# Two-layer graph attention network with segment softmax and gated residual

A Trainium2 kernel in raw Bass, and a series of changes to it. Each change is traced through the code, then its result is given.

Node features stay in `X`, and each layer runs as a series of phases that end with cleared semaphores and an all-engine barrier. `pass_a` works on groups of `GT` edge tiles: the gpsimd engine gathers source rows, the vector engine builds one-hot matrices, the tensor engine transposes them and expands the destination window, and the vector engine writes attention logits into `W`. `edge_softmax` normalises the logits over each destination's edges, and `pass_b` weights the kept rows, multiplies them with one-hot matrices on the tensor engine and adds the results into windows of `SUM`. In the two passes most buffers and PSUM banks rotate over two or four slots, and counting semaphores tested by `done`, `wait` or `wait_ge` order the handovers between engines and transfers. Further phases transpose `SUM` back to rows, apply the gate and the norm, and store `X`.

## The inputs

The reference program's inputs, by name, type and shape:

~~~text
x: float32 [12500, 128]
src: int32 [212500]
dst: int32 [212500]
edge_attr_128: float32 [212500, 128]
L0_gnn_Wq: float32 [128, 128]
L0_gnn_bq: float32 [128]
L0_gnn_Wk: float32 [128, 128]
L0_gnn_bk: float32 [128]
L0_gnn_Wv: float32 [128, 128]
L0_gnn_bv: float32 [128]
L0_gnn_Ws: float32 [128, 128]
L0_gnn_bs: float32 [128]
L0_gnn_Wg: float32 [384, 1]
L0_gnn_bg: float32 [1]
L0_gnn_gamma: float32 [128]
L0_gnn_beta: float32 [128]
L0_gnn_alpha: float32 []
L1_gnn_W_src: float32 [128, 128]
L1_gnn_W_dst: float32 [128, 128]
L1_gnn_W_edge: float32 [128, 128]
L1_gnn_attn_src: float32 [4, 32]
L1_gnn_attn_dst: float32 [4, 32]
L1_gnn_attn_edge: float32 [4, 32]
~~~

## The kernel

This version passes the check below. Parts that the changes do not touch are left out, as marked.

~~~python
from contextlib import ExitStack
import numpy as np
import concourse.bass as bass
from concourse import mybir
from concourse.alu_op_type import AluOpType as ALU
ACT = mybir.ActivationFunctionType
AX = mybir.AxisListType.X
F32 = mybir.dt.float32
I32 = mybir.dt.int32
P = 128
D = 128
H = 4
HD = D // H
GT = 4
CT = P // H
EPS = 1e-5
SLOPE = 0.2
BIG = 1e30
def sizes(n_nodes, n_edges):
    node_tiles = -(-(n_nodes + P + 1) // P)
    node_tiles += node_tiles % 2
    unit = P * P
    return node_tiles, -(-n_edges // unit) * P
def build(nc, A, n_nodes, n_edges):
    NT, ET = sizes(n_nodes, n_edges)
    NP = NT * P
    EP = ET * P
    G = ET // GT
    C = ET // CT
    ST = ET // P
    SL = ST * P
    assert G % 4 == 0 and G >= 12 and ET * H == C * P and C % GT == 0 and NP <= 2 * ET * H and 7 * SL <= NP
    def dram(name, shape):
        return nc.dram_tensor(name, shape, F32, kind="Internal").ap()
# ... lines 35 to 42 left out
    with ExitStack() as ctx:
        def sb(name, shape, dt=F32):
            return ctx.enter_context(nc.sbuf_tensor(name, shape, dt))
        phase_sems = []
        def sem(name):
            phase_sems.append(nc.alloc_semaphore(name=name))
            return phase_sems[-1]
        def phase(program, *args):
            program(*args)
            nc.clear_and_free_semaphores(phase_sems)
            nc.all_engine_barrier()
            phase_sems.clear()
        def sems(name, n):
            return [sem(f"{name}{i}") for i in range(n)]
        X = sb("X", [P, NT, D])
        SUM = sb("SUM", [P, NP])
        W = sb("W", [P, 2 * ET * H])
        W1, W2 = W[:, 0:ET * H], W[:, ET * H:2 * ET * H]
        REL = sb("REL", [P, ET])
        SRC = sb("SRC", [P, ET], I32)
        SCR = sb("SCR", [P, 9472])
        ident = sb("ident", [P, P])
        iota_row = sb("iota_row", [P, P])
        psum = [ctx.enter_context(nc.psum_tensor(f"bank{i}", [P, 512], F32)) for i in range(8)]
        class Carve:
            def __init__(self):
                self.at = 0
            def __call__(self, n):
                self.at += n
                assert self.at <= SCR.shape[1], self.at
                return SCR[:, self.at - n:self.at]
        def chained(eng, s):
            count = [0]
            def link(ins):
                count[0] += 1
                ins.then_inc(s, 1)
                eng.wait_ge(s, count[0])
            return link
        def wait(eng, s, value):
            if not isinstance(value, int) or value > 0:
                eng.wait_ge(s, value)
        def done(eng, s, i, k, each=1):
            n = len(s)
            wait(eng, s[k % n], (i * (4 // n) + k // n + 1) * each)
        def loop(eng, n, body):
            body(0)
            if n > 1:
                with eng.Fori(1, n) as i:
                    body(i)
        def loop_ahead(eng, n, body):
            body(0, False)
            with eng.Fori(1, n - 1) as i:
                body(i, False)
            body(n - 1, True)
        def window_starts(eng, engine, first, i):
            return nc.values_load_multi_w_load_instructions(first[0:1, bass.ds(i * 4 * GT, 4 * GT)], engines=[engine],
                                                            min_val=0, max_val=n_nodes)[1]
        def cols(t, start, n):
            return t[:, bass.ds(start, n)]
        def setup():
# ... lines 103 to 107 left out
            with nc.Block() as block:
                @block.sync
                def _(sp):
                    sp.dma_start(SRC[:, :], A["src_tiles"]).then_inc(s_load, 16)
                    sp.dma_start(dst_i, A["dst_tiles"]).then_inc(s_load, 16)
                    sp.dma_start(first_i, A["tile_first"].partition_broadcast(P)).then_inc(s_load, 16)
                    for c in range(2):
                        ts = slice(c * NT // 2, (c + 1) * NT // 2)
                        sp.dma_start(X[:, ts, :], A["x"].rearrange("(t p) d -> p t d", p=P)[:, ts, :]).then_inc(s_load, 16)
                    sp.wait_ge(s_load, 5 * 16)
                @block.gpsimd
                def _(pool):
                    pool.memset(ident[:, :], 0.0).then_inc(s_const, 1)
                    pool.iota(iota_i, pattern=[[1, P]], base=0, channel_multiplier=0).then_inc(s_iota, 1)
                    pool.wait_ge(s_const, 1)
                    pool.affine_select(out=ident[:, :], in_=ident[:, :], compare_op=ALU.not_equal, fill=1.0,
                                       base=0, pattern=[[-1, P]], channel_multiplier=1).then_inc(s_const, 1)
                @block.vector
                def _(dve):
                    link = chained(dve, s_chain)
                    dve.wait_ge(s_iota, 1)
                    link(nc.vector.tensor_copy(iota_row[:, :], iota_i))
                    dve.wait_ge(s_load, 5 * 16)
                    link(nc.vector.tensor_tensor(REL[:, :], dst_i, first_i, ALU.subtract))
        def moments(link, st, mean, dev, var, s_var):
            link(nc.vector.tensor_tensor(mean, st[:, :, 1], st[:, :, 4], ALU.add))
            link(nc.vector.tensor_scalar(mean, mean, 0.5, None, ALU.mult))
            link(nc.vector.tensor_tensor(dev, st[:, :, 1], st[:, :, 4], ALU.subtract))
            link(nc.vector.tensor_scalar(dev, dev, 0.5, None, ALU.mult))
            link(nc.vector.tensor_tensor(dev, dev, dev, ALU.mult))
            link(nc.vector.tensor_tensor(var, st[:, :, 2], st[:, :, 5], ALU.add))
            link(nc.vector.tensor_scalar(var, var, 1.0 / D, EPS, ALU.mult, ALU.add))
            nc.vector.tensor_tensor(var, var, dev, ALU.add).then_inc(s_var, 1)
# ... lines 141 to 145 left out
                def _(dve):
                    link = chained(dve, s_chain)
                    def step_dve(i):
                        for k in range(2):
                            t = bass.ds(i * 2 + k, 1)
                            nc.vector.bn_stats(st[:, t, :].rearrange("p a k -> p (a k)"),
                                               X[:, t, :].rearrange("p a d -> p (a d)")).then_inc(s_stats, 1)
                    loop(dve, NT // 2, step_dve)
                    dve.wait_ge(s_stats, NT)
                    mean, dev, var = tmp[:, 0:NT], tmp[:, NT:2 * NT], tmp[:, 2 * NT:3 * NT]
                    moments(link, st, mean, dev, var, s_var)
                    dve.wait_ge(s_std, 1)
                    link(nc.vector.reciprocal(scale_out, var))
                    link(nc.vector.scalar_tensor_tensor(shift_out, mean, -1.0, scale_out, ALU.mult, ALU.mult))
                @block.scalar
                def _(act):
                    act.wait_ge(s_var, 1)
                    var = tmp[:, 2 * NT:3 * NT]
                    nc.scalar.activation(var, var, ACT.Sqrt).then_inc(s_std, 1)
        def node_tables(layer):
# ... lines 166 to 189 left out
            with nc.Block() as block:
                @block.sync
                def _(sp):
                    for to, of in loads:
                        sp.dma_start(to, of).then_inc(s_w, 16)
                    def step_sp(i):
                        for s in range(2):
                            wait(sp, s_out[s], i + 1)
                            for to, of in stores(bass.ds((i * 2 + s) * P, P), out[s]):
                                sp.dma_start(to, of).then_inc(s_stored[s], 16)
                    loop(sp, NT // 2, step_sp)
                    for s in range(2):
                        sp.wait_ge(s_stored[s], NT // 2 * each)
                @block.scalar
                def _(act):
                    def step_act(i):
                        for s in range(2):
                            t = i * 2 + s
                            wait(act, s_T[s], i)
                            nc.scalar.activation(h[s], X[:, bass.ds(t, 1), :].rearrange("p a d -> p (a d)"),
                                                 ACT.Relu, bias=cols(shift, t, 1), scale=cols(scale, t, 1)).then_inc(s_h[s], 1)
                        for s in range(2):
                            wait(act, s_T[s], i + 1)
                            wait(act, s_mm[s], i)
                            nc.scalar.copy(hT[s], psum[s][:, 0:D]).then_inc(s_hT[s], 1)
                    loop(act, NT // 2, step_act)
                @block.tensor
                def _(pe):
                    pe.wait_ge(s_w, len(loads) * 16)
                    def step_pe(i):
                        for s in range(2):
                            wait(pe, s_h[s], i + 1)
                            wait(pe, s_hT[s], i)
                            nc.tensor.transpose(psum[s][:, 0:D], h[s], ident[:, :]).then_inc(s_T[s], 1)
                        for s in range(2):
                            wait(pe, s_hT[s], i + 1)
                            wait(pe, s_free[s], i)
                            nc.tensor.matmul(psum[2 + s][:, 0:width], hT[s], weights, start=True, stop=True).then_inc(s_mm[s], 1)
                    loop(pe, NT // 2, step_pe)
                @block.vector
                def _(dve):
                    dve.wait_ge(s_w, len(loads) * 16)
                    def step_dve(i):
                        for s in range(2):
                            bank, o = psum[2 + s], out[s]
                            wait(dve, s_mm[s], i + 1)
                            wait(dve, s_stored[s], i * each)
                            if layer == 0:
                                nc.vector.tensor_tensor(o, bank[:, :], extra, ALU.add).then_inc(s_out[s], 1)
                                wait(dve, s_out[s], i + 1)
                                dve.sem_inc(s_free[s], 1)
                            else:
                                at = X[:, bass.ds(i * 2 + s, 1), :].rearrange("p a d -> p (a d)")
                                nc.vector.tensor_copy(o[:, 0:D], bank[:, 0:D])
                                nc.vector.tensor_tensor(at, at, bank[:, D:2 * D], ALU.add)
                                wait(dve, s_out[1 - s], i + s)
                                nc.vector.tensor_tensor(prod, bank[:, 0:2 * D], extra, ALU.mult).then_inc(s_free[s], 1)
                                wait(dve, s_free[s], i + 1)
                                nc.vector.tensor_reduce(o[:, D:D + 2 * H], prod.rearrange("p (a d) -> p a d", d=HD), AX, ALU.add).then_inc(s_out[s], 1)
                    loop(dve, NT // 2, step_dve)
        def pass_a(layer):
# ... lines 251 to 269 left out
            s_win, s_side = (sems(f"{name}_{x}", 4) for x in ("window", "side"))
            s_hot, s_T, s_hotT, s_log = (sems(f"{name}_{x}", 2) for x in ("onehot", "T", "onehotT", "logits"))
            s_xe = sems(f"{name}_xedge", 4) if layer == 1 else None
            with nc.Block() as block:
                @block.sync
                def _(sp):
                    sp.dma_start(first, A["tile_first"]).then_inc(s_first, 16)
                    if layer == 1:
                        sp.dma_start(w_edge, A["W_edge"]).then_inc(s_prep, 16)
                        sp.wait_ge(s_zero, 1)
                        for h in range(H):
                            sp.dma_start(blockdiag[h * HD:(h + 1) * HD, h:h + 1],
                                         A["attn_edge"][h:h + 1, :].rearrange("a d -> d a")).then_inc(s_prep, 16)
                    sp.wait_ge(s_first, 16)
                    def step_sp(i):
                        starts = window_starts(sp, mybir.EngineType.SP, first, i)
                        for k in range(4):
                            g = i * 4 + k
                            done(sp, s_side, i, k - 4)
                            for j in range(GT):
                                sp.dma_start(window[k][:, j * win:(j + 1) * win], wtable[bass.ds(starts[k * GT + j], P), :]).then_inc(s_win[k], 16)
                            if layer == 1:
                                sp.dma_start(xe[k], A["xe_T"][:, bass.ds(g * GT * P, GT * P)]).then_inc(s_xe[k], 16)
                    loop(sp, G // 4, step_sp)
                @block.scalar
                def _(act):
                    def stage_index(i, k):
                        nc.scalar.copy(index[k % 4], cols(SRC, (i * 4 + k) * GT, GT)).then_inc(s_index[k % 4], 1)
                    for k in range(4):
                        stage_index(0, k)
                    def step_act(i, last):
                        for k in range(4):
                            done(act, s_T, i, k)
                            done(act, s_side, i, k - 2)
                            nc.scalar.copy(onehotT[k % 2], psum[k % 2][:, :]).then_inc(s_hotT[k % 2], 1)
                            done(act, s_got, i, k, 16 * GT)
                            kept = got[k].rearrange("p (t d) -> p t d", t=GT)[:, :, feat:feat + D]
                            to = gathered[bass.ds(i * 4 + k, 1), :, :].rearrange("a p (t d) -> (a p) t d", t=GT)
                            act.dma_start(to, kept).then_inc(s_kept[k], 16)
                            if not last:
                                stage_index(i, k + 4)
                    loop_ahead(act, G // 4, step_act)
                    for k in range(4):
                        act.wait_ge(s_kept[k], G // 4 * 16)
                @block.gpsimd
                def _(pool):
                    nc.gpsimd.memset(turn[:, 0:1], 0.0).then_inc(s_turn, 1)
                    pool.wait_ge(s_turn, 1)
                    def step_pool(i):
                        for k in range(4):
                            wait(pool, s_turn, i * 4 + k + 1)
                            done(pool, s_index, i, k)
                            done(pool, s_used, i, k - 4)
                            done(pool, s_kept, i, k - 4, 16)
                            nc.gpsimd.tensor_tensor(turn[:, 1:2], turn[:, 0:1], turn[:, 0:1], ALU.add).then_inc(s_turn, 1)
                            for j in range(GT):
                                pool.indirect_dma_start(out=got[k][:, j * row:(j + 1) * row], out_offset=None, in_=table,
                                                        in_offset=bass.IndirectOffsetOnAxis(ap=index[k][:, j:j + 1], axis=0)).then_inc(s_got[k], 16)
                    loop(pool, G // 4, step_pool)
                @block.tensor
                def _(pe):
                    if layer == 1:
                        pe.wait_ge(s_prep, 5 * 16)
                        nc.tensor.matmul(psum[4][:, 0:H], w_edge, blockdiag, start=True, stop=True).then_inc(s_w4, 1)
                        pe.wait_ge(s_w4, 2)
                    def transposes(i, k):
                        done(pe, s_hot, i, k)
                        done(pe, s_hotT, i, k - 2)
                        for j in range(GT):
                            last = nc.tensor.transpose(psum[k % 2][:, j * P:(j + 1) * P], onehot[k % 2][:, j * P:(j + 1) * P], ident[:, :])
                        last.then_inc(s_T[k % 2], 1)
                    def side(i, k):
                        done(pe, s_hotT, i, k)
                        done(pe, s_win, i, k, 16 * GT)
                        done(pe, s_used, i, k - 2)
                        bank, s = psum[2 + k % 2], k % 2
                        if layer == 1:
                            done(pe, s_xe, i, k, 16)
                        for j in range(GT):
                            hot = onehotT[s][:, j * P:(j + 1) * P]
                            if layer == 0:
                                last = nc.tensor.matmul(bank[:, j * D:(j + 1) * D], hot, window[k][:, j * D:(j + 1) * D], start=True, stop=True)
                            else:
                                w = window[k][:, j * H:(j + 1) * H]
                                nc.tensor.matmul(bank[:, j * H:(j + 1) * H], hot, w, start=True, stop=True)
                                o = bank[:, (GT + j) * H:(GT + j + 1) * H]
                                nc.tensor.matmul(o, hot, w, start=True, stop=False)
                                last = nc.tensor.matmul(o, xe[k][:, j * P:(j + 1) * P], w4, start=False, stop=True)
                        last.then_inc(s_side[k], 1)
                    transposes(0, 0)
                    def step_pe(i, last):
                        for k in range(4):
                            if not (last and k == 3):
                                transposes(i, k + 1)
                            side(i, k)
                    loop_ahead(pe, G // 4, step_pe)
                @block.vector
                def _(dve):
                    if layer == 1:
                        nc.vector.memset(blockdiag, 0.0).then_inc(s_zero, 1)
                        dve.wait_ge(s_w4, 1)
                        nc.vector.tensor_copy(w4, psum[4][:, 0:H]).then_inc(s_w4, 1)
                    def one_hots(i, k):
                        done(dve, s_T, i, k - 2)
                        rel = cols(REL, (i * 4 + k) * GT, GT).unsqueeze(2).broadcast_to([P, GT, P])
                        nc.vector.tensor_tensor(onehot[k % 2].rearrange("p (t n) -> p t n", t=GT), rel,
                                                iota_row[:, :].unsqueeze(1).broadcast_to([P, GT, P]), ALU.is_equal).then_inc(s_hot[k % 2], 1)
                    def logits(i, k):
                        done(dve, s_side, i, k)
                        done(dve, s_got, i, k, 16 * GT)
                        done(dve, s_log, i, k - 2)
                        rows = got[k].rearrange("p (t d) -> p t d", t=GT)
                        at, bank, w = (i * 4 + k) * GT * H, psum[2 + k % 2], work[k % 2]
                        if layer == 0:
                            nc.vector.tensor_tensor(w.rearrange("p (t d) -> p t d", t=GT), rows[:, :, 0:D],
                                                    bank[:, :].rearrange("p (t d) -> p t d", t=GT), ALU.mult).then_inc(s_used[k], 1)
                            done(dve, s_used, i, k)
                            nc.vector.tensor_reduce(cols(W1, at, GT * H), w.rearrange("p (a d) -> p a d", d=HD), AX, ALU.add).then_inc(s_log[k % 2], 1)
                        else:
                            w1, w2 = w[:, 0:GT * H], w[:, GT * H:2 * GT * H]
                            nc.vector.tensor_copy(w2, bank[:, GT * H:2 * GT * H])
                            nc.vector.tensor_tensor(w1.rearrange("p (t h) -> p t h", t=GT), rows[:, :, D:D + H],
                                                    bank[:, 0:GT * H].rearrange("p (t h) -> p t h", t=GT), ALU.add).then_inc(s_used[k], 1)
                            done(dve, s_used, i, k)
                            nc.vector.scalar_tensor_tensor(cols(W1, at, GT * H), w1, SLOPE, w1, ALU.mult, ALU.max)
                            nc.vector.scalar_tensor_tensor(cols(W2, at, GT * H), w2, SLOPE, w2, ALU.mult, ALU.max).then_inc(s_log[k % 2], 1)
                    one_hots(0, 0)
                    def step_dve(i, last):
                        for k in range(4):
                            if not (last and k == 3):
                                one_hots(i, k + 1)
                            logits(i, k)
                    loop_ahead(dve, G // 4, step_dve)
        def transpose_all(name, src, dst):
            stage = SCR[:, SCR.shape[1] - GT * P:]
            s_stage, s_T, s_copied = (sem(f"{name}_{x}") for x in ("stage", "T", "copied"))
            with nc.Block() as block:
                @block.scalar
                def _(act):
                    def step_act(i):
                        wait(act, s_T, i)
                        nc.scalar.copy(stage, cols(src, i * GT * P, GT * P)).then_inc(s_stage, 1)
                    loop(act, C // GT, step_act)
                @block.tensor
                def _(pe):
                    def step_pe(i):
                        wait(pe, s_stage, i + 1)
                        wait(pe, s_copied, i)
                        for j in range(GT):
                            last = nc.tensor.transpose(psum[0][:, j * P:(j + 1) * P], stage[:, j * P:(j + 1) * P], ident[:, :])
                        last.then_inc(s_T, 1)
                    loop(pe, C // GT, step_pe)
                @block.vector
                def _(dve):
                    def step_dve(i):
                        wait(dve, s_T, i + 1)
                        nc.vector.tensor_copy(cols(dst, i * GT * P, GT * P), psum[0][:, :]).then_inc(s_copied, 1)
                    loop(dve, C // GT, step_dve)
        def edge_softmax(name, W, scale):
            carve = Carve()
            keep_prev, keep_next, head_part, tail_part, cost = (carve(SL) for _ in range(5))
# ... lines 431 to 443 left out
            with nc.Block() as block:
                @block.sync
                def _(sp):
                    line = A["dst_line"]
                    for n, to in ((0, keep_prev), (1, cost), (2, keep_next)):
                        sp.dma_start(to.bitcast(I32), line[n:n + EP].rearrange("(p n) -> p n", p=P)).then_inc(s_idx, 16)
                    sp.dma_start(rows_of(rows_out), rows3).then_inc(s_dma, 16)
                    sp.wait_ge(s_dma, 16)
                    for h in range(H):
                        sp.dma_start(heads[:, h, :].rearrange("p (t e) -> p t e", e=P), heads_of(rows_out, h)).then_inc(s_heads, 16)
                    for h in range(H):
                        sp.wait_ge(s_weights, h + 1)
                        sp.dma_start(heads_of(rows_in, h), heads[:, h, :].rearrange("p (t e) -> p t e", e=P)).then_inc(s_dma, 16)
                    sp.wait_ge(s_dma, (1 + H) * 16)
                    sp.dma_start(rows3, rows_of(rows_in)).then_inc(s_back, 16)
                    sp.wait_ge(s_back, 16)
                @block.vector
                def _(dve):
# ... lines 462 to 480 left out
                    def carries(per_strip, none, op0, op1):
# ... lines 482 to 487 left out
                        v.tensor_tensor_scan(strip_b[0:1, 0:P][:, ::-1], per_strip[0:1, P:2 * P][:, ::-1],
                                             psum[0][0:1, P:2 * P][:, ::-1], none, op0, op1).then_inc(s_strips, 1)
                        dve.wait_ge(s_Tstrips, turns[0] - 1)
                        link(v.tensor_copy(carry, psum[1][:, 0:2]))
# ... lines 492 to 516 left out
                def _(act):
                    for h in range(H):
                        act.wait_ge(s_sub, h + 1)
                        nc.scalar.activation(heads[:, h, :], heads[:, h, :], ACT.Exp, scale=scale).then_inc(s_exp, 1)
                @block.tensor
                def _(pe):
                    for n in range(1 + 2 * H):
                        ends = (flags[:, 0:1], flags[:, 1:2]) if n == 0 else (fwd[:, SL - 1:SL], bwd[:, 0:1])
                        pe.wait_ge(s_ends, n + 1)
                        nc.tensor.transpose(psum[0][0:1, 0:P], ends[0], ident[:, :])
                        nc.tensor.transpose(psum[0][0:1, P:2 * P], ends[1], ident[:, :]).then_inc(s_Tends, 1)
                        if n:
                            pe.wait_ge(s_strips, n)
                            nc.tensor.transpose(psum[1][:, 0:1], strip_f[0:1, 0:P], ident[0:1, 0:1])
                            nc.tensor.transpose(psum[1][:, 1:2], strip_b[0:1, 1:P + 1], ident[0:1, 0:1]).then_inc(s_Tstrips, 1)
            transpose_all(f"{name}_in", rows, W)
        def pass_b(layer):
            name = f"b{layer}"
            carve = Carve()
            kept = [carve(GT * D) for _ in range(4)]
            onehot, msg = ([carve(GT * P) for _ in range(2)] for _ in range(2))
            apart = carve(GT * P)
            if layer == 1:
                xe, total = ([carve(GT * P) for _ in range(n)] for n in (4, 2))
                w_edge_T = carve(D)
            first = carve(ET)[0:1, :].bitcast(I32)
            s_first = sem(f"{name}_first")
            s_kept = sems(f"{name}_kept", 4)
            s_msg = sems(f"{name}_msg", 4)
            s_hot, s_sum = (sems(f"{name}_{x}", 2) for x in ("onehot", "sum"))
            s_add, s_zero, s_apart = (sem(f"{name}_{x}") for x in ("add", "zero", "apart"))
            if layer == 1:
                s_xe, s_he = (sems(f"{name}_{x}", 4) for x in ("xedge", "hedge"))
                s_me, s_total = (sems(f"{name}_{x}", 2) for x in ("msgedge", "total"))
            s_read = s_sum if layer == 0 else s_total
            full = msg if layer == 0 else total
            with nc.Block() as block:
                @block.sync
                def _(sp):
                    sp.dma_start(first, A["tile_first"]).then_inc(s_first, 16)
                    if layer == 1:
                        sp.dma_start(w_edge_T, A["W_edge_T"]).then_inc(s_first, 16)
                    def step_sp(i):
                        for k in range(4):
                            g = i * 4 + k
                            done(sp, s_msg, i, k - 4)
                            sp.dma_start(kept[k], gathered[bass.ds(g, 1), :, :].rearrange("a p n -> (a p) n")).then_inc(s_kept[k], 16)
                            if layer == 1:
                                done(sp, s_he, i, k - 4)
                                sp.dma_start(xe[k], A["xe_T"][:, bass.ds(g * GT * P, GT * P)]).then_inc(s_xe[k], 16)
                    loop(sp, G // 4, step_sp)
                by_head = lambda t: t.rearrange("p (a d) -> p a d", d=HD)
                def weights_of(t, i, k):
                    return cols(t, (i * 4 + k) * GT * H, GT * H).unsqueeze(2).broadcast_to([P, GT * H, HD])
                @block.scalar
                def _(act):
                    def step_act(i):
                        for k in range(4):
                            wait(act, s_apart, 2 * (i * 4 + k))
                            for j in range(GT):
                                last = nc.scalar.activation(apart[:, j * P:(j + 1) * P], iota_row[:, :], ACT.Abs, scale=-1.0,
                                                            bias=cols(REL, (i * 4 + k) * GT + j, 1))
                            last.then_inc(s_apart, 1)
                            act.wait_ge(s_apart, 2 * (i * 4 + k) + 1)
                            done(act, s_sum, i, k - 2)
                            nc.scalar.activation(onehot[k % 2], apart, ACT.Relu, scale=-1.0, bias=1.0).then_inc(s_hot[k % 2], 1)
                            act.wait_ge(s_hot[k % 2], i * 2 + k // 2 + 1)
                            act.sem_inc(s_apart, 1)
                    loop(act, G // 4, step_act)
                @block.gpsimd
                def _(pool):
                    def step_pool(i):
                        for k in range(4):
                            done(pool, s_kept, i, k, 16)
                            done(pool, s_read, i, k - 2)
                            nc.gpsimd.tensor_tensor(by_head(msg[k % 2]), by_head(kept[k]), weights_of(W1, i, k), ALU.mult).then_inc(s_msg[k], 1)
                    loop(pool, G // 4, step_pool)
                @block.tensor
                def _(pe):
                    def edges(i, k):
                        done(pe, s_xe, i, k, 16)
                        done(pe, s_me, i, k - 2)
                        for j in range(GT):
                            last = nc.tensor.matmul(psum[4 + k % 2][:, j * D:(j + 1) * D], xe[k % 4][:, j * P:(j + 1) * P], w_edge_T, start=True, stop=True)
                        last.then_inc(s_he[k % 4], 1)
                    if layer == 1:
                        pe.wait_ge(s_first, 32)
                    if layer == 1:
                        edges(0, 0)
                    def step_pe(i, last_turn):
                        for k in range(4):
                            if layer == 1 and not (last_turn and k == 3):
                                edges(i, k + 1)
                            done(pe, s_hot, i, k)
                            done(pe, s_msg if layer == 0 else s_total, i, k)
                            wait(pe, s_add, (i * 4 + k - 1) * GT)
                            for j in range(GT):
                                last = nc.tensor.matmul(psum[k % 2][:, j * P:(j + 1) * P], full[k % 2][:, j * D:(j + 1) * D],
                                                        onehot[k % 2][:, j * P:(j + 1) * P], start=True, stop=True)
                            last.then_inc(s_sum[k % 2], 1)
                    loop_ahead(pe, G // 4, step_pe)
                @block.vector
                def _(dve):
                    nc.vector.memset(SUM[:, :], 0.0).then_inc(s_zero, 1)
                    dve.wait_ge(s_zero, 1)
                    dve.wait_ge(s_first, 32 if layer == 1 else 16)
                    def edge_messages(i, k):
                        done(dve, s_he, i, k)
                        done(dve, s_sum, i, k - 2)
                        nc.vector.tensor_tensor(by_head(total[k % 2]), by_head(psum[4 + k % 2][:, :]), weights_of(W2, i, k), ALU.mult).then_inc(s_me[k % 2], 1)
                    def all_messages(i, k):
                        done(dve, s_msg, i, k)
                        done(dve, s_me, i, k)
                        nc.vector.tensor_tensor(total[k % 2], total[k % 2], msg[k % 2], ALU.add).then_inc(s_total[k % 2], 1)
                    def add(i, k, j, starts):
                        t = (i * 4 + k) * GT + j
                        wait(dve, s_add, t)
                        w = SUM[:, bass.ds(starts[k * GT + j], P)]
                        nc.vector.tensor_tensor(w, w, psum[k % 2][:, j * P:(j + 1) * P], ALU.add).then_inc(s_add, 1)
                    if layer == 1:
                        edge_messages(0, 0)
                        all_messages(0, 0)
                    def step_dve(i, last):
                        starts = window_starts(dve, mybir.EngineType.DVE, first, i)
                        for k in range(4):
                            ahead = layer == 1 and not (last and k == 3)
                            if ahead:
                                edge_messages(i, k + 1)
                            done(dve, s_sum, i, k)
                            add(i, k, 0, starts)
                            add(i, k, 1, starts)
                            if ahead:
                                all_messages(i, k + 1)
                            add(i, k, 2, starts)
                            add(i, k, 3, starts)
                    loop_ahead(dve, G // 4, step_dve)
        def sums_to_rows(name, onto_x):
            carve = Carve()
            stage = [carve(P) for _ in range(2)]
            s_stage, s_T, s_copied = (sems(f"{name}_{x}", 2) for x in ("stage", "T", "copied"))
            with nc.Block() as block:
                @block.scalar
                def _(act):
                    def step_act(i):
                        for s in range(2):
                            wait(act, s_T[s], i)
                            nc.scalar.copy(stage[s], cols(SUM, (i * 2 + s) * P, P)).then_inc(s_stage[s], 1)
                    loop(act, NT // 2, step_act)
                @block.tensor
                def _(pe):
                    def step_pe(i):
                        for s in range(2):
                            wait(pe, s_stage[s], i + 1)
                            wait(pe, s_copied[s], i)
                            nc.tensor.transpose(psum[s][:, 0:P], stage[s], ident[:, :]).then_inc(s_T[s], 1)
                    loop(pe, NT // 2, step_pe)
                @block.vector
                def _(dve):
                    def step_dve(i):
                        for s in range(2):
                            wait(dve, s_T[s], i + 1)
                            if onto_x:
                                x = X[:, bass.ds(i * 2 + s, 1), :].rearrange("p a d -> p (a d)")
                                nc.vector.tensor_tensor(x, x, psum[s][:, 0:P], ALU.add).then_inc(s_copied[s], 1)
                            else:
                                nc.vector.tensor_copy(cols(SUM, (i * 2 + s) * P, P), psum[s][:, 0:P]).then_inc(s_copied[s], 1)
                    loop(dve, NT // 2, step_dve)
        def gate_and_norm():
# ... lines 685 to 688 left out
            z, dev, var, mean = carve(NT), carve(NT), carve(NT), carve(NT)
            stats = carve(6 * NT)
            alpha, neg_bg = carve(1), carve(1)
            skip = W[:, 0:NP]
            s_load, s_chain, s_z, s_e, s_stats, s_var, s_std = (sem(f"g_{x}") for x in ("load", "chain", "z", "e", "stats", "var", "std"))
            t3 = lambda t: t.rearrange("p (t d) -> p t d", d=D)
            with nc.Block() as block:
                @block.sync
                def _(sp):
                    sp.dma_start(t3(skip), skip_table.rearrange("(t p) d -> p t d", p=P)).then_inc(s_load, 16)
                    for to, of in ((wg, A["Wg"].rearrange("n a -> (n a)")), (gamma, A["gamma"]), (beta, A["beta"]), (alpha, A["alpha"]), (neg_bg, A["bg"])):
                        sp.dma_start(to, of.partition_broadcast(P)).then_inc(s_load, 16)
                    sp.wait_ge(s_load, 6 * 16)
                @block.scalar
                def _(act):
                    act.wait_ge(s_z, 1)
                    nc.scalar.activation(z, z, ACT.Exp, scale=-1.0).then_inc(s_e, 1)
                    act.wait_ge(s_var, 1)
                    nc.scalar.activation(var, var, ACT.Sqrt).then_inc(s_std, 1)
                @block.vector
                def _(dve):
                    link, v = chained(dve, s_chain), nc.vector
                    over = lambda row, n: row.unsqueeze(1).broadcast_to([P, n, D])
                    spread = lambda col, n: col.unsqueeze(2).broadcast_to([P, n, D])
                    dve.wait_ge(s_load, 6 * 16)
                    for c in range(NT // chunk_tiles):
                        n = chunk_tiles
                        sl, ts = slice(c * n * D, (c + 1) * n * D), slice(c * n, (c + 1) * n)
                        sk, agg = skip[:, sl], SUM[:, sl]
                        link(v.tensor_tensor(t3(tmp), t3(sk), over(wg[:, 0:D], n), ALU.mult))
                        link(v.tensor_reduce(z[:, ts], t3(tmp), AX, ALU.add))
                        link(v.tensor_tensor(t3(tmp), t3(agg), over(wg[:, D:2 * D], n), ALU.mult))
                        link(v.tensor_reduce(var[:, ts], t3(tmp), AX, ALU.add))
                        link(v.tensor_tensor(sk, sk, agg, ALU.subtract))
                        link(v.tensor_tensor(t3(tmp), t3(sk), over(wg[:, 2 * D:3 * D], n), ALU.mult))
                        link(v.tensor_reduce(dev[:, ts], t3(tmp), AX, ALU.add))
                    link(v.tensor_tensor(z, z, var, ALU.add))
                    link(v.scalar_tensor_tensor(z, z, neg_bg, dev, ALU.add, ALU.add))
                    dve.sem_inc(s_z, 1)
                    dve.wait_ge(s_e, 1)
                    link(v.tensor_scalar(z, z, 1.0, None, ALU.add))
                    link(v.reciprocal(z, z))
                    link(v.tensor_tensor(t3(skip), t3(skip), spread(z, NT), ALU.mult))
                    link(v.tensor_tensor(SUM[:, :], SUM[:, :], skip, ALU.add))
                    st = stats.rearrange("p (t k) -> p t k", k=6)
                    for t in range(NT):
                        v.bn_stats(stats[:, 6 * t:6 * t + 6], SUM[:, t * D:(t + 1) * D]).then_inc(s_stats, 1)
                    dve.wait_ge(s_stats, NT)
                    moments(link, st, mean, dev, var, s_var)
                    dve.wait_ge(s_std, 1)
                    link(v.reciprocal(var, var))
                    link(v.tensor_tensor(t3(SUM[:, :]), t3(SUM[:, :]), spread(mean, NT), ALU.subtract))
                    link(v.tensor_tensor(t3(SUM[:, :]), t3(SUM[:, :]), spread(var, NT), ALU.mult))
                    link(v.tensor_tensor(t3(SUM[:, :]), t3(SUM[:, :]), over(gamma, NT), ALU.mult))
                    link(v.tensor_tensor(t3(SUM[:, :]), t3(SUM[:, :]), over(beta, NT), ALU.add))
                    link(v.tensor_scalar(skip, SUM[:, :], 0.0, alpha, ALU.min, ALU.mult))
                    link(v.scalar_tensor_tensor(SUM[:, :], SUM[:, :], 0.0, skip, ALU.max, ALU.add))
                    flat = X[:, :, :].rearrange("p t d -> p (t d)")
                    link(v.tensor_tensor(flat, flat, SUM[:, :], ALU.add))
        def store():
            s_stored = sem("o_stored")
            whole, rest = n_nodes // P, n_nodes % P
            with nc.Block() as block:
                @block.sync
                def _(sp):
                    sp.dma_start(A["out"][0:whole * P, :].rearrange("(t p) d -> p t d", p=P), X[:, 0:whole, :]).then_inc(s_stored, 16)
                    if rest:
                        sp.dma_start(A["out"][whole * P:n_nodes, :], X[0:rest, whole, :]).then_inc(s_stored, 16)
                    sp.wait_ge(s_stored, 16 * (2 if rest else 1))
# ... lines 758 to 771 left out
def kernel(x, src, dst, edge_attr_128, L0_gnn_Wq, L0_gnn_bq, L0_gnn_Wk, L0_gnn_bk, L0_gnn_Wv, L0_gnn_bv,
# ... lines 773 to 777 left out
    NT, ET = sizes(n_nodes, n_edges)
# ... lines 779 to 803 left out
    for name, a in arrays.items():
        a = np.ascontiguousarray(a)
        ins[f"in_{name}"] = a
        A[name] = nc.dram_tensor(f"in_{name}", a.shape, mybir.dt.from_np(a.dtype), kind="ExternalInput").ap()
    A["out"] = nc.dram_tensor("out", (n_nodes, D), F32, kind="ExternalOutput").ap()
# ... lines 809 to 812 left out
~~~

## The check

Each version is built for the chip and then run in the instruction-level simulator with its race detector on. The run must end, and the outputs must be finite and agree with the reference within bounds. A version can fail by a data race (a PSUM bank conflict among them), a semaphore race, a deadlock, NaN or inf, wrong values, a read of memory that it has not written, or a refusal by the build. The simulator fills memory that was never written with NaN and refuses most reads of bytes that still belong to an earlier tile.

## Change 1, to the kernel above

~~~diff
--- before.py
+++ after.py
@@ -698,7 +698,7 @@
                     sp.dma_start(t3(skip), skip_table.rearrange("(t p) d -> p t d", p=P)).then_inc(s_load, 16)
                     for to, of in ((wg, A["Wg"].rearrange("n a -> (n a)")), (gamma, A["gamma"]), (beta, A["beta"]), (alpha, A["alpha"]), (neg_bg, A["bg"])):
                         sp.dma_start(to, of.partition_broadcast(P)).then_inc(s_load, 16)
-                    sp.wait_ge(s_load, 6 * 16)
+                    sp.wait_ge(s_load, 5 * 16)
                 @block.scalar
                 def _(act):
                     act.wait_ge(s_z, 1)
@@ -710,7 +710,7 @@
                     link, v = chained(dve, s_chain), nc.vector
                     over = lambda row, n: row.unsqueeze(1).broadcast_to([P, n, D])
                     spread = lambda col, n: col.unsqueeze(2).broadcast_to([P, n, D])
-                    dve.wait_ge(s_load, 6 * 16)
+                    dve.wait_ge(s_load, 5 * 16)
                     for c in range(NT // chunk_tiles):
                         n = chunk_tiles
                         sl, ts = slice(c * n * D, (c + 1) * n * D), slice(c * n, (c + 1) * n)
~~~

In `gate_and_norm` the change lowers the `s_load` threshold from `6 * 16` to `5 * 16` in both the sync program and the vector program. Two things are to be checked: whether the vector wait guarantees that `skip`, `wg`, `gamma`, `beta`, `alpha` and `neg_bg` have all landed before they are read, and whether every `s_load` increment has arrived before `phase` clears the semaphores.

The sync program issues six transfers on `s_load`: one into `skip` and five from the loop over `wg`, `gamma`, `beta`, `alpha` and `neg_bg`. Each adds 16, so the full count is 96, while `dve.wait_ge(s_load, 5 * 16)` asks for 80. The Trainium skill's page "DMA: Bandwidth & Descriptors" states that each engine of a transfer adds its own +1 when its data lands, and that completion is not FIFO per issuing engine. The count of 80 can therefore come from the first five transfers, from the last five, or from a mixture. With `skip` outstanding, the vector engine passes and its first multiply reads `sk` before the bytes arrive.

`sp.wait_ge(s_load, 5 * 16)` stands directly behind the six issues and sets the same 80 against the same 96. It too can be met by different sets of transfers. When it passes at 80, 16 of the 96 are still due, and the sync program no longer holds back `nc.clear_and_free_semaphores(phase_sems)` for them. The value does not determine which transfers have finished, which is a race on `s_load`.

Verdict: it fails with a semaphore race.

Result: the version failed with a semaphore race.

~~~text
SemaphoreRace: SP (I-3705) waits for semaphore $100 g_load >= 80, which can be met by SP (I-3486) (incremented it to 16), SP (I-3487) (incremented it to 32), SP (I-3488) (incremented it to 48), SP (I-3489) (incremented it to 64), SP (I-3490) (incremented it to 80) and also by SP (I-3487) (incremented it to 32), SP (I-3488) (incremented it to 48), SP (I-3489) (incremented it to 64), SP (I-3490) (incremented it to 80), SP (I-3491) (incremented it to 96): on hardware the wait may pass after either.
~~~

## Change 2, to the kernel above

~~~diff
--- before.py
+++ after.py
@@ -280,7 +280,6 @@
                         for h in range(H):
                             sp.dma_start(blockdiag[h * HD:(h + 1) * HD, h:h + 1],
                                          A["attn_edge"][h:h + 1, :].rearrange("a d -> d a")).then_inc(s_prep, 16)
-                    sp.wait_ge(s_first, 16)
                     def step_sp(i):
                         starts = window_starts(sp, mybir.EngineType.SP, first, i)
                         for k in range(4):
~~~

The change removes the sync engine's wait for `s_first` to reach 16 ahead of `step_sp` in `pass_a`. Two things are to be checked: whether the register loads in `window_starts` read `first` only after the `tile_first` transfer has landed, and whether the increment of `s_first` is certain to arrive before `phase` clears that semaphore.

`sp.dma_start(first, A["tile_first"]).then_inc(s_first, 16)` starts the transfer that writes `first`. In layer 0 the next thing the sync engine does is `step_sp(0)`, whose `window_starts` loads `first[0:1, bass.ds(i * 4 * GT, 4 * GT)]`, the first 16 entries, into registers. Issuing a transfer does not complete it: the Trainium skill's page "DMA: Bandwidth & Descriptors" says only the full 16 on its semaphore means that all data landed. In layer 1 `sp.wait_ge(s_zero, 1)` lies between, but it is raised by the vector engine's memset of `blockdiag` and says nothing about `first`. The loads can thus take older bytes, which then become the rows in `wtable[bass.ds(starts[k * GT + j], P), :]`. Write and read of `first` are unordered, a data race.

As for the clear, the five programs of `pass_a` now mention `s_first` only in its increment. No wait on `s_first` keeps the phase from ending before the 16 arrive, a second risk. The register loads of turn 0 come long before the clear, so the race on `first` is met first.

Verdict: it fails with a data race.

Result: the version failed with a data race.

~~~text
RaceCondition: Single-core race (core 0)
READ(SUM) without proper synchronization with prior op WRITE(SUM) that updates a0_first to 16, but this READ only waited on a0_first >= 0 since its last clear or decrement (180 increments before that are not counted). The prior op is SDMA packets on HWDGE queue of SP (qSPDynamicHW) engines 0 (#312 on engine 0).
Prior Instruction I-405 :  SP DMACopy out=[dt.int32@SUM_set:[[12800, 1], [1, 1664]]] in=[dt.int32@in_tile_first_set:[[1664, 1], [1, 1664]]] queue=qSPDynamicHW mode=Copy oob_is_err=True cce_op=AluOpType.bypass single_packet=False ant_dge_precooked=True  update:S[a0_first]+=16
[cut]
~~~

## Change 3, to the kernel above

~~~diff
--- before.py
+++ after.py
@@ -293,11 +293,10 @@
                     loop(sp, G // 4, step_sp)
                 @block.scalar
                 def _(act):
-                    def stage_index(i, k):
-                        nc.scalar.copy(index[k % 4], cols(SRC, (i * 4 + k) * GT, GT)).then_inc(s_index[k % 4], 1)
-                    for k in range(4):
-                        stage_index(0, k)
-                    def step_act(i, last):
+                    def step_act(i):
+                        for k in range(4):
+                            done(act, s_got, i, k - 4, 16 * GT)
+                            nc.scalar.copy(index[k], cols(SRC, (i * 4 + k) * GT, GT)).then_inc(s_index[k], 1)
                         for k in range(4):
                             done(act, s_T, i, k)
                             done(act, s_side, i, k - 2)
@@ -306,9 +305,7 @@
                             kept = got[k].rearrange("p (t d) -> p t d", t=GT)[:, :, feat:feat + D]
                             to = gathered[bass.ds(i * 4 + k, 1), :, :].rearrange("a p (t d) -> (a p) t d", t=GT)
                             act.dma_start(to, kept).then_inc(s_kept[k], 16)
-                            if not last:
-                                stage_index(i, k + 4)
-                    loop_ahead(act, G // 4, step_act)
+                    loop(act, G // 4, step_act)
                     for k in range(4):
                         act.wait_ge(s_kept[k], G // 4 * 16)
                 @block.gpsimd
@@ -535,7 +532,6 @@
             carve = Carve()
             kept = [carve(GT * D) for _ in range(4)]
             onehot, msg = ([carve(GT * P) for _ in range(2)] for _ in range(2))
-            apart = carve(GT * P)
             if layer == 1:
                 xe, total = ([carve(GT * P) for _ in range(n)] for n in (4, 2))
                 w_edge_T = carve(D)
@@ -568,21 +564,6 @@
                 by_head = lambda t: t.rearrange("p (a d) -> p a d", d=HD)
                 def weights_of(t, i, k):
                     return cols(t, (i * 4 + k) * GT * H, GT * H).unsqueeze(2).broadcast_to([P, GT * H, HD])
-                @block.scalar
-                def _(act):
-                    def step_act(i):
-                        for k in range(4):
-                            wait(act, s_apart, 2 * (i * 4 + k))
-                            for j in range(GT):
-                                last = nc.scalar.activation(apart[:, j * P:(j + 1) * P], iota_row[:, :], ACT.Abs, scale=-1.0,
-                                                            bias=cols(REL, (i * 4 + k) * GT + j, 1))
-                            last.then_inc(s_apart, 1)
-                            act.wait_ge(s_apart, 2 * (i * 4 + k) + 1)
-                            done(act, s_sum, i, k - 2)
-                            nc.scalar.activation(onehot[k % 2], apart, ACT.Relu, scale=-1.0, bias=1.0).then_inc(s_hot[k % 2], 1)
-                            act.wait_ge(s_hot[k % 2], i * 2 + k // 2 + 1)
-                            act.sem_inc(s_apart, 1)
-                    loop(act, G // 4, step_act)
                 @block.gpsimd
                 def _(pool):
                     def step_pool(i):
@@ -620,35 +601,36 @@
                     nc.vector.memset(SUM[:, :], 0.0).then_inc(s_zero, 1)
                     dve.wait_ge(s_zero, 1)
                     dve.wait_ge(s_first, 32 if layer == 1 else 16)
+                    def one_hots(i, k):
+                        done(dve, s_sum, i, k - 2)
+                        rel = cols(REL, (i * 4 + k) * GT, GT).unsqueeze(2).broadcast_to([P, GT, P])
+                        nc.vector.tensor_tensor(onehot[k % 2].rearrange("p (t n) -> p t n", t=GT), rel,
+                                                iota_row[:, :].unsqueeze(1).broadcast_to([P, GT, P]), ALU.is_equal).then_inc(s_hot[k % 2], 1)
                     def edge_messages(i, k):
                         done(dve, s_he, i, k)
                         done(dve, s_sum, i, k - 2)
                         nc.vector.tensor_tensor(by_head(total[k % 2]), by_head(psum[4 + k % 2][:, :]), weights_of(W2, i, k), ALU.mult).then_inc(s_me[k % 2], 1)
-                    def all_messages(i, k):
                         done(dve, s_msg, i, k)
                         done(dve, s_me, i, k)
                         nc.vector.tensor_tensor(total[k % 2], total[k % 2], msg[k % 2], ALU.add).then_inc(s_total[k % 2], 1)
-                    def add(i, k, j, starts):
-                        t = (i * 4 + k) * GT + j
-                        wait(dve, s_add, t)
-                        w = SUM[:, bass.ds(starts[k * GT + j], P)]
-                        nc.vector.tensor_tensor(w, w, psum[k % 2][:, j * P:(j + 1) * P], ALU.add).then_inc(s_add, 1)
-                    if layer == 1:
-                        edge_messages(0, 0)
-                        all_messages(0, 0)
+                    def add(i, k, starts):
+                        done(dve, s_sum, i, k)
+                        for j in range(GT):
+                            t = (i * 4 + k) * GT + j
+                            wait(dve, s_add, t)
+                            w = SUM[:, bass.ds(starts[k * GT + j], P)]
+                            last = nc.vector.tensor_tensor(w, w, psum[k % 2][:, j * P:(j + 1) * P], ALU.add).then_inc(s_add, 1)
+                    def ahead(i, k):
+                        one_hots(i, k)
+                        if layer == 1:
+                            edge_messages(i, k)
+                    ahead(0, 0)
                     def step_dve(i, last):
                         starts = window_starts(dve, mybir.EngineType.DVE, first, i)
                         for k in range(4):
-                            ahead = layer == 1 and not (last and k == 3)
-                            if ahead:
-                                edge_messages(i, k + 1)
-                            done(dve, s_sum, i, k)
-                            add(i, k, 0, starts)
-                            add(i, k, 1, starts)
-                            if ahead:
-                                all_messages(i, k + 1)
-                            add(i, k, 2, starts)
-                            add(i, k, 3, starts)
+                            if not (last and k == 3):
+                                ahead(i, k + 1)
+                            add(i, k, starts)
                     loop_ahead(dve, G // 4, step_dve)
         def sums_to_rows(name, onto_x):
             carve = Carve()
~~~

The change stages `index` at the start of each turn in `pass_a`, and in `pass_b` builds `onehot` on the vector engine and folds `all_messages` into `edge_messages`. Two things are to be checked: whether `index[k]` is overwritten only after the gathers reading it have completed, and whether the waits on `s_sum`, `s_he`, `s_msg`, `s_total` and `s_add` can all be met in the new order.

Four gathers read `index[k]` each turn, and each adds 16 to `s_got[k]`. `done(act, s_got, i, k - 4, 16 * GT)` evaluates to `(i + (k - 4) // 4 + 1) * 64`, that is `i * 64`: every gather of turns 0 to `i - 1`. Only then is `index[k]` overwritten. The count is reachable, because the scalar engine already awaited it before the previous turn's `act.dma_start(to, kept)`.

In `pass_b`, with groups numbered g, the vector engine runs `ahead(g + 1)` and then `add(g)`. Inside `ahead(g)`, `s_sum` of g-2 was already awaited by its add, so `onehot` and `total` are rewritten after the matmuls of g-2 that read that slot. `s_he` of g needs `edges`, which stands behind the matmuls of g-2 and needs `s_me` of g-2. `s_msg` of g needs `s_total` of g-2, or `s_sum` of g-2 in layer 0. `s_total` is raised within `edge_messages`. The transfers behind `s_kept` and `s_xe` of g wait for nothing later than `s_msg` and `s_he` of g-4.

`add(g)` needs matmuls that await `s_hot` and, in layer 1, `s_total` of g, raised by `ahead(g)`, and `s_add` at `(g - 1) * GT`, the adds through g-2. Every wait leads back to earlier vector work, so no circle closes.

Verdict: it passes the check.

Result: the version passed the check.
